# A change to a kernel

A Trainium2 kernel in Tile. Each change is traced through the code before it is run; then its result is given, and at the end why.

## The inputs

From the reference program:

~~~python
kernel_name = 'mk_sandwich_d1_jaxref_r4_19b08c'
~~~

The reference program's inputs, by name, type and shape:

~~~text
L0_attn_x: float32 [1, 2048, 512]
L0_attn_Wq: float32 [512, 512]
L0_attn_Wk: float32 [512, 512]
L0_attn_Wv: float32 [512, 512]
L0_attn_Wo: float32 [512, 512]
L0_attn_Wbeta: float32 [512, 16]
L0_attn_ln_w: float32 [16, 32]
L0_attn_ln_b: float32 [16, 32]
L0_attn_Wg1: float32 [512, 32]
L0_attn_Wg2: float32 [32, 512]
L0_attn_norm_w: float32 [512]
L0_ffn_gate_w: float32 [512, 1536]
L0_ffn_up_w: float32 [512, 1536]
L0_ffn_down_w: float32 [1536, 512]
L0_ffn_gate_scale: float32 [1536]
L0_ffn_up_scale: float32 [1536]
L0_ffn_down_scale: float32 [512]
~~~

## The kernel

This version passes the check below. Parts that the changes do not touch are left out, as marked.

~~~python
from contextlib import ExitStack
import numpy as np
import concourse.bass as bass
import concourse.tile as tile
from concourse import mybir
from concourse._compat import with_exitstack
F32 = mybir.dt.float32
F32R = mybir.dt.float32r
I32 = mybir.dt.int32
AF = mybir.ActivationFunctionType
ALU = mybir.AluOpType
AX = mybir.AxisListType
P = 128
T = 2048
D = 512
NH, DH, CH = 16, 32, 16
NF = 12
NB = T // P
NC = P // CH
NHALF = 4
FB = 512
_CONST = [("ident", 128), ("causal", 128), ("bsel", 16)]
_PARAM = [
    ("lw", 64), ("lb", 64), ("lwt", 4), ("lbt", 4), ("nwt", 4), ("gs", NF), ("us", NF), ("ds", D),
]
SW = 33
def _columns(spec):
    at, out = 0, {}
    for name, n in spec:
        out[name] = (at, at + n)
        at += n
    return out, at
def _constants():
    r = np.arange(P)
    v = {}
    v["ident"] = r[:, None] == r[None, :]
    v["causal"] = r[:, None] <= r[None, :]
    v["bsel"] = r[:, None] == 32 + np.arange(NH)[None, :]
    return np.concatenate([np.asarray(v[n], np.float32).reshape(P, w) for n, w in _CONST], axis=1)
HOP, SIDE_HOP, LOAD = 0.12, 0.5, 3.5
R_W = 1.0
R_PRE, R_SCO, R_POST = 0.0, 0.2, 0.9
class Event:
    def __init__(self):
        self.at = None
    def set(self, at):
        self.at = at
class Slots:
    def __init__(self, n):
        self.free = [0.0] * n
    def put(self, at):
        self.free.append(at)
class Sched:
    SLACK = {"PE": 0.3, "DVE": 0.1, "ACT": 0.1, "POOL": 0.0, "SP": 0.0}
    def __init__(self):
        self.engine = {"PE": 0.0, "DVE": 0.0, "ACT": 0.0, "POOL": 0.0, "SP": 0.0}
        self.tasks = []
        self.table = None
        self.now = 0.0
    def add(self, gen, rank, chain=False):
        task = dict(gen=gen, rank=rank, ready=self.now, last=None, chain=chain, need=None)
        self.tasks.append(task)
        self._advance(task, None)
    def _advance(self, task, value):
        try:
            task["req"] = task["gen"].send(value)
        except StopIteration:
            self.tasks.remove(task)
    def _settle(self):
        again = True
        while again:
            again = False
            for task in sorted(self.tasks, key=lambda t: t["rank"]):
                kind = task["req"][0]
                if kind == "wait" and task["req"][1].at is not None:
                    task["ready"] = max(task["ready"], task["req"][1].at)
                    task["last"] = None
# ... lines 78 to 94 left out
    def _us(self, task):
        us, table = task["req"][2], task["req"][5]
        return us + (1.28 if table not in (None, self.table) else 0.0)
    def _start(self, task):
        eng = task["req"][1]
        hop = 0.0 if task["last"] in (None, eng) else HOP if task["chain"] else SIDE_HOP
        return max(self.engine[eng], task["ready"] + hop)
    def run(self):
        while True:
            self._settle()
            ops = [t for t in self.tasks if t["req"][0] == "op"]
            if not ops:
                assert not self.tasks, [t["gen"].__name__ for t in self.tasks]
                return
            need = {}
            for t in ops:
                if t["chain"]:
                    at = self._start(t)
                    need[t["req"][1]] = at
                    for eng, after in (t["req"][3] or {}).items():
                        need.setdefault(eng, at + after)
            best = None
            for eng in self.engine:
                mine = [(self._start(t), t) for t in ops if t["req"][1] == eng]
                fit = [
                    (s, t) for s, t in mine
                    if t["chain"] or eng not in need or s + self._us(t) <= need[eng] + self.SLACK[eng]
                ]
                if not fit:
                    continue
                first = min(s for s, _ in fit)
                s, t = min(((s, t) for s, t in fit if s <= first + 1e-9), key=lambda x: x[1]["rank"])
                if best is None or s < best[0]:
                    best = (s, t)
            s, t = best
            eng, dur = t["req"][1], self._us(t)
            self.table = t["req"][5] or self.table
            self.engine[eng] = s + dur
            self.now = max(self.now, s)
            t["ready"] = s + dur + t["req"][4]
            t["last"] = eng
            self._advance(t, t["ready"])
def op(eng, us, need=None, late=0.0, table=None):
    return ("op", eng, us, need, late, table)
@with_exitstack
# ... lines 140 to 155 left out
):
    nc = tc.nc
    PSUM = bass.MemoryType.PSUM
    tt, ts, stt = nc.vector.tensor_tensor, nc.vector.tensor_scalar, nc.vector.scalar_tensor_tensor
    gtt, act, dma = nc.gpsimd.tensor_tensor, nc.scalar.activation, nc.sync.dma_start
    const = ctx.enter_context(tc.tile_pool(name="const", bufs=1))
    small = ctx.enter_context(tc.tile_pool(name="small", bufs=4))
    dram = ctx.enter_context(tc.tile_pool(name="dram", bufs=1, space=bass.MemoryType.DRAM))
    def rsqrt(src, shape, scale, eps, pool, tag):
        xs = pool.tile(shape, F32, tag=tag + "x", name=tag + "x")
        ts(xs, src, scale, eps, ALU.mult, ALU.add)
        yi = pool.tile(shape, I32, tag=tag + "i", name=tag + "i")
        ts(yi, xs.bitcast(I32), 1, None, ALU.logical_shift_right)
        ts(yi, yi, -1.0, 1597463007.0, ALU.mult, ALU.add)
        y = yi.bitcast(F32)
        for n in range(3):
            t = pool.tile(shape, F32, tag=tag + "t", name=tag + "t")
            tt(t, xs, y, ALU.mult)
            stt(t, t, -0.5, y, ALU.mult, ALU.mult)
            z = pool.tile(shape, F32, tag=tag + f"y{n % 2}", name=tag + f"y{n}")
            stt(z, t, 1.5, y, ALU.add, ALU.mult)
            y = z
        return y
    eps5 = const.tile([P, 1], F32, tag="eps5", name="eps5")
    nc.vector.memset(eps5, 1e-5)
    eps6 = const.tile([P, 1], F32, tag="eps6", name="eps6")
    nc.vector.memset(eps6, 1e-6)
    cap = const.tile([P, 1], F32, tag="cap", name="cap")
    nc.vector.memset(cap, -(2.0**109) * 448.0**2)
    xa = const.tile([P, NB, D], F32, tag="xa", name="xa")
    xr = x.rearrange("o (n p) d -> p (o n) d", p=P)
    outr = out.rearrange("o (n p) d -> p (o n) d", p=P)
# ... lines 188 to 190 left out
    cs = const.tile([P, cn], F32, tag="cs", name="cs")
    nc.scalar.dma_start(cs, cst)
    ps = const.tile([P, pn], F32, tag="ps", name="ps")
    nc.gpsimd.dma_start(ps, prm)
    def C(name):
        return cs[:, ccol[name][0] : ccol[name][1]]
    def V(name):
        return ps[:, pcol[name][0] : pcol[name][1]]
    ident, causal, bsel = C("ident"), C("causal"), C("bsel")
    nwt, gsc, usc, dsc = V("nwt"), V("gs"), V("us"), V("ds")
    w8d = [dram.tile([P, 3, D], F32, tag=f"w8d{f}", name=f"w8d{f}") for f in range(NF)]
    with ExitStack() as st1:
        w1 = st1.enter_context(tc.tile_pool(name="w1", bufs=1))
        b2 = st1.enter_context(tc.tile_pool(name="b2", bufs=2))
        b1 = st1.enter_context(tc.tile_pool(name="b1", bufs=1))
        sc = st1.enter_context(tc.tile_pool(name="sc", bufs=2))
        state = st1.enter_context(tc.tile_pool(name="state", bufs=3))
        p_kh = st1.enter_context(tc.tile_pool(name="p_kh", bufs=1, space=PSUM))
        p_up = st1.enter_context(tc.tile_pool(name="p_up", bufs=1, space=PSUM))
        p_gen = st1.enter_context(tc.tile_pool(name="p_gen", bufs=5, space=PSUM))
        def load_w(src, name):
            t = w1.tile([P, 4, D], F32, tag=name, name=name)
            dma(t, src.rearrange("(k p) n -> p k n", p=P))
            return t
        wk_s = load_w(wk, "wk_s")
        wv_s = load_w(wv, "wv_s")
        wgb_s = w1.tile([P, 4, P], F32, tag="wgb_s", name="wgb_s")
        nc.scalar.dma_start(wgb_s, wgb.rearrange("(k p) n -> p k n", p=P))
        wg2_s = w1.tile([P, D], F32, tag="wg2_s", name="wg2_s")
        nc.scalar.dma_start(wg2_s, wg2)
        wq_s = load_w(wq, "wq_s")
        dma(xa[:, 1:2, :], xr[:, 1:2, :])
        wo_s = load_w(wo, "wo_s")
        for n in range(2, NB, 2):
            dma(xa[:, n : n + 2, :], xr[:, n : n + 2, :])
        lwb = w1.tile([P, D], F32, tag="lwb", name="lwb")
        lbb = w1.tile([P, D], F32, tag="lbb", name="lbb")
# ... lines 228 to 232 left out
        wbb = w1.tile([P, D], F32, tag="wbb", name="wbb")
# ... lines 234 to 238 left out
        for n in range(2):
            t = w1.tile([P, NC, 4, 64], F32, tag=f"kb{n}", name=f"kb{n}")
            nc.gpsimd.memset(t, 0.0)
            kbs.append(t)
            t = w1.tile([P, NHALF, 2, P], F32, tag=f"kr{n}", name=f"kr{n}")
            nc.gpsimd.memset(t, 0.0)
            krs.append(t)
            t = w1.tile([P, NHALF, 2, 3, SW], F32, tag=f"row{n}", name=f"row{n}")
# ... lines 247 to 250 left out
            t = w1.tile([P, NHALF, 6, 2], F32, tag=f"z{n}", name=f"z{n}")
            nc.vector.memset(t, -float(DH))
            zs.append(t)
            t = w1.tile([P, 2, 5, SW], F32, tag=f"e{n}", name=f"e{n}")
# ... lines 255 to 257 left out
        nums = p_kh.tile([P, D], F32, tag="kh", name="kh")
        kh = nums[:, 0 : 2 * DH].rearrange("p (r e) -> p r e", r=2)
        ups = p_up.tile([P, 2, D], F32, tag="up", name="up")
        up = ups[:, :, 0 : 2 * DH]
        sched = Sched()
        gen, tables = Slots(5), Slots(1)
        ready = [Event() for _ in range(NB)]
# ... lines 265 to 270 left out
        done = [Event() for _ in range(NB)]
        made = [Event() for _ in range(NB)]
        front = [Event() for _ in range(NB)]
        kr_in = [Event() for _ in range(2 * NB)]
        data = [{n: Event() for n in ("last_ot", "stored", "scored", "beta", "qt_in")} for _ in range(NB)]
        kc_d = [dram.tile([P, D], F32, tag=f"kc_d{n}", name=f"kc_d{n}") for n in range(2)]
        tg_d = [dram.tile([P, NH, SW], F32, tag=f"tg_d{n}", name=f"tg_d{n}") for n in range(2)]
        vb_d = [dram.tile([P, D], F32, tag=f"vb_d{n}", name=f"vb_d{n}") for n in range(2)]
        heads = [P, NH, DH]
        def by_head(ap):
            return ap.rearrange("p (h e) -> p h e", e=DH)
        def over(ap):
            return ap.unsqueeze(2).to_broadcast(heads)
        def head_rsqrt(src, scale, tag):
            yield op("ACT", 0.65)
            sq = b2.tile([P, D], F32, tag="sq", name="sq")
            act(sq, src, AF.Square)
            yield op("DVE", 0.73)
            ss = small.tile([P, NH], F32, tag=tag + "s", name="ss")
            nc.vector.tensor_reduce(ss, by_head(sq), AX.X, ALU.add)
            yield ("take", tables, 1)
            end = yield op("ACT", 0.3, table="sqrt")
            z = small.tile([P, NH], F32, tag=tag + "z", name="z")
            act(z, ss, AF.Sqrt, bias=eps6, scale=scale)
            tables.put(end)
            yield op("DVE", 0.28)
            r = small.tile([P, NH], F32, tag=tag + "r", name="r")
            nc.vector.reciprocal(r, z)
            return r
        def norm_row(src, tag):
            yield op("DVE", 0.73)
            st = small.tile([P, 6], F32, tag=tag + "st", name="st")
            nc.vector.bn_stats(st, src)
            yield op("DVE", 0.18)
            mv = small.tile([P, 2], F32, tag=tag + "mv", name="mv")
            nc.vector.bn_aggr(mv, st)
            yield ("take", tables, 1)
            end = yield op("ACT", 0.3, table="sqrt")
            z = small.tile([P, 1], F32, tag=tag + "z", name="z")
            act(z, mv[:, 1:2], AF.Sqrt, bias=eps5)
            tables.put(end)
            yield op("DVE", 0.4)
            r = small.tile([P, 1], F32, tag=tag + "r", name="r")
            nc.vector.reciprocal(r, z)
            nb = small.tile([P, 1], F32, tag=tag + "nb", name="nb")
            stt(nb, mv[:, 0:1], -1.0, r, ALU.mult, ALU.mult)
            return r, nb
        def turned(src, dst):
            yield ("take", gen, 1)
            yield op("PE", 0.6)
            pt = p_gen.tile([P, 4, P], F32, tag="gen", name="pt")
            for k in range(4):
                nc.tensor.transpose(pt[:, k, :], src[:, k * P : (k + 1) * P], ident)
            if dst is not None:
                end = yield op("ACT", 0.65)
                nc.scalar.copy(dst, pt)
                gen.put(end)
            return pt
        def product(lhs, rhs, name):
            yield ("take", gen, 1)
            pp = None
            for k in range(4):
                yield op("PE", 1.0)
                if pp is None:
                    pp = p_gen.tile([P, D], F32, tag="gen", name=name)
                nc.tensor.matmul(pp, lhsT=lhs[:, k, :], rhs=rhs[:, k, :], start=(k == 0), stop=(k == 3))
            return pp
        def pre(b):
            d = data[b]
            if b >= 1:
                yield ("wait", front[b - 1])
            if b >= 2:
                yield ("wait", made[b - 2])
            r, nb = yield from norm_row(xa[:, b, :], "x")
            yield op("ACT", 0.65)
            xn = b1.tile([P, D], F32, tag="xn", name="xn")
            act(xn, xa[:, b, :], AF.Identity, bias=nb, scale=r)
            xt = b2.tile([P, 4, P], F32, tag="xt", name="xt")
# ... lines 349 to 355 left out
            kn = b2.tile([P, D], F32, tag="kn", name="kn")
# ... lines 357 to 369 left out
            if b >= 2:
                yield ("wait", begun[b - 1])
                yield ("wait", at_in[b - 2])
            pt = yield from turned(kn, None)
            yield op("ACT", 0.65)
            kt = b2.tile([P, 4, P], F32, tag="kt", name="kt")
# ... lines 376 to 385 left out
            ready[b].set(end)
            yield ("wait", d["stored"])
            yield ("wait", d["scored"])
            made[b].set(end)
        def load_kr(b, half, stored):
            yield ("wait", stored)
            n = 2 * b + half
            if n >= 2:
                yield ("wait", half_out[n - 2])
            src = kc_d[b % 2].rearrange("(c n i) (r q e) -> q n c (i r) e", c=CH, n=2, r=2, q=8)
            dst = krs[n % 2].rearrange("p i r k -> p (i r) k")
            for q in range(8):
                t = yield op("SP", 0.6)
                sl, at = slice(CH * q, CH * q + CH), 32 * (q % 4)
                dma(dst[sl, :, at : at + DH], src[q, half])
            kr_in[n].set(t + LOAD)
        def pre_v(b, xt, got_k):
            d = data[b]
            pv = yield from product(xt, wv_s, "pv")
            if b:
                yield ("wait", data[b - 1]["stored"])
            end = yield op("ACT", 0.65)
            u = b1.tile([P, D], F32, tag="u", name="u")
            nc.scalar.copy(u, pv)
            gen.put(end)
            yield ("wait", got_k)
            yield op("POOL", 1.35)
            gtt(u, u, d["kn"], ALU.subtract)
# ... lines 414 to 418 left out
            m = small.tile([P, NH], F32, tag="tm", name="tm")
# ... lines 420 to 423 left out
            tg = b1.tile([P, NH, SW], F32, tag="tg", name="tg")
            gtt(tg[:, :, 0:DH], by_head(u), over(m), ALU.subtract)
            yield ("wait", d["beta"])
            yield op("ACT", 0.3)
            act(tg[:, :, DH], d["sb"], AF.Copy, scale=-2.0)
# ... lines 429 to 433 left out
            for half in range(2):
                sched.add(load_rows(b, half), rank=b + R_PRE - 1)
        def load_rows(b, half):
            n = 2 * b + half
            if n >= 2:
                yield ("wait", half_out[n - 2])
            row = rows[n % 2]
            t = yield op("SP", 0.6)
            src = tg_d[b % 2].rearrange("(n c i) (r q) e -> n q (c i r) e", c=CH, n=2, r=2)
            dma(row.rearrange("p i r s e -> p (i r) s e")[:, :, 2, :], src[half])
            yield ("at", t + LOAD)
            t = yield op("POOL", 0.2)
            nc.gpsimd.tensor_copy(zs[n % 2][:, :, 4, :], row[:, :, :, 2, DH])
            half_in[n].set(t)
        def pre_sig(b, xt):
# ... lines 449 to 451 left out
            for k in range(4):
                yield op("PE", 0.28)
                if pg is None:
                    pg = p_gen.tile([P, P], F32, tag="gen", name="pg")
                nc.tensor.matmul(pg, lhsT=wgb_s[:, k, :], rhs=xt[:, k, :], start=(k == 0), stop=(k == 3))
            end = yield op("ACT", 0.3)
            gb = b1.tile([P, P], F32, tag="gb", name="gb")
            nc.scalar.copy(gb, pg)
            gen.put(end)
            if b >= 1:
                yield ("wait", data[b - 1]["scored"])
            if b >= 3:
                yield ("wait", done[b - 3])
            yield ("take", gen, 3)
            yield op("PE", 0.28)
            pb = p_gen.tile([P, NH], F32, tag="gen", name="pb")
            nc.tensor.matmul(pb, lhsT=gb, rhs=bsel, start=True, stop=True)
            yield op("PE", 1.0)
            pgt = p_gen.tile([P, D], F32, tag="gen", name="pgt")
            nc.tensor.matmul(pgt, lhsT=gb, rhs=wg2_s, start=True, stop=True)
            pq = None
            for k in range(4):
                yield op("PE", 1.0)
                if pq is None:
                    pq = p_gen.tile([P, D], F32, tag="gen", name="pq")
                nc.tensor.matmul(pq, lhsT=xt[:, k, :], rhs=wq_s[:, k, :], start=(k == 0), stop=(k == 3))
            front[b].set(sched.now)
            sb = b2.tile([P, NH], F32, tag="sb", name="sb")
            sg = b2.tile([P, D], F32, tag="sg", name="sg", bufs=3)
            sq = b1.tile([P, D], F32, tag="sgq", name="sgq")
# ... lines 482 to 492 left out
            act(small.tile([P, 1], F32, tag="back", name="back"), eps6, AF.Sqrt)
# ... lines 494 to 499 left out
            q = b2.tile([P, D], F32, tag="q", name="q", bufs=3)
            tt(q, pq, sq, ALU.mult)
            gen.put(end)
            qt = b2.tile([P, 4, P], F32, tag="qt", name="qt", bufs=3)
# ... lines 504 to 510 left out
        def scores(b):
            d = data[b]
            yield ("wait", ready[b])
            yield ("wait", d["qt_in"])
            if b:
                yield ("wait", at_out[b - 1])
            at = b1.tile([P, NH, P], F32, tag="at", name="at")
            yield ("take", gen, 4)
            pa = []
            for g in range(4):
                yield op("PE", 0.5)
                for h in range(4):
                    sl = slice(32 * h, 32 * h + 32)
                    if g == 0:
                        pa.append(p_gen.tile([P, 4, P], F32, tag="gen", name="pa"))
                    nc.tensor.matmul(
                        pa[h][:, g, :], lhsT=d["kt"][sl, g, :], rhs=d["qt"][sl, g, :], start=True, stop=True,
                    )
            for h in range(4):
                end = yield op("ACT", 0.65)
                view = at[:, h : NH : 4, :]
                nc.scalar.copy(view, pa[h])
                gen.put(end)
                sched.add(mask(b, view, h), rank=b + R_SCO)
            d["at"] = at
        def mask(b, view, h):
            t = yield op("POOL", 1.35)
            gtt(view, view, causal.unsqueeze(1).to_broadcast([P, 4, P]), ALU.mult)
            if h == 3:
                at_in[b].set(t)
        def post(b):
            d = data[b]
            if b:
                yield ("wait", at_out[b - 1])
            if b > 1:
                yield ("wait", done[b - 2])
            yield ("wait", vb_out[b])
            yield ("wait", at_in[b])
            yield op("SP", 0.5, late=LOAD)
            vbt = b1.tile([P, D], F32, tag="vbt", name="vbt")
# ... lines 551 to 553 left out
            for g in range(4):
                yield op("PE", 0.4)
                if qh is None:
                    qh = p_gen.tile([P, 4, P], F32, tag="gen", name="qh")
# ... lines 558 to 572 left out
            oh = b2.tile([P, 4, P], F32, tag="oh", name="oh", bufs=1)
# ... lines 574 to 577 left out
            r = yield from head_rsqrt(pt, 1.0 / DH, "q")
            end = yield op("DVE", 0.75)
            o = b2.tile([P, D], F32, tag="o", name="o")
# ... lines 581 to 588 left out
            r = yield from head_rsqrt(o, 1.0 / DH, "o")
            yield op("POOL", 1.35)
            gtt(by_head(o), by_head(o), over(r), ALU.mult)
            if b:
                yield ("wait", d["last_ot"])
            ot = b1.tile([P, 4, P], F32, tag="ot", name="ot")
            yield from turned(o, ot)
# ... lines 596 to 598 left out
            r, nb = yield from norm_row(po, "y")
            if b:
                yield ("wait", done[b - 1])
            end = yield op("ACT", 0.65)
            y = b1.tile([P, D], F32, tag="y", name="y")
# ... lines 604 to 629 left out
        def chain():
            ops = chain_ops()
            S = state.tile([P, 4, DH], F32, tag="S0", name="S0")
            nc.vector.memset(S, 0.0)
            full = [P, 2, DH]
            for b in range(NB):
                yield ("wait", ready[b])
                if b >= 2:
                    yield ("wait", at_out[b - 2])
                for i in range(NC):
                    n, ii = 2 * b + i // NHALF, i % NHALF
# ... lines 641 to 649 left out
                    if ii == 0:
                        yield ("wait", half_in[n])
                    e = es[i % 2]
                    yield next(step)
# ... lines 654 to 659 left out
                    sd = small.tile([P, 2], F32, tag="sd", name="sd")
# ... lines 661 to 668 left out
                    k1 = small.tile([P, 2, 2], F32, tag="k1", name="k1")
# ... lines 670 to 676 left out
                    k2 = small.tile([P, 2, 2], F32, tag="k2", name="k2")
                    tt(k2, y[:, 0:4:3, :], sd.unsqueeze(1).to_broadcast([P, 2, 2]), ALU.mult)
                    yield next(step)
                    k3 = small.tile([P, 2], F32, tag="k3", name="k3")
                    stt(k3, y[:, 2, :], -1.0, k2[:, 0, :], ALU.mult, ALU.subtract)
                    t4 = yield next(step)
                    k4 = small.tile([P, 2], F32, tag="k4", name="k4")
# ... lines 684 to 689 left out
                    vb = sc.tile([P, 2, DH], F32, tag="vb", name="vb", bufs=3)
# ... lines 691 to 693 left out
                    if ii == 0:
                        yield ("wait", kr_in[n])
                    t = yield next(step)
                    for r in range(2):
# ... lines 698 to 706 left out
                    S2 = state.tile([P, 4, DH], F32, tag="S0" if i == NC - 1 else "S", name="S")
# ... lines 708 to 711 left out
                    S = S2
        def give(b, i, vb):
            yield op("SP", 0.6, late=2.5)
            dst = vb_d[b % 2].rearrange("(n c) (r q e) -> n q c r e", c=CH, r=2, q=8)
            dma(dst[i], vb)
            if i == NC - 1:
                vb_out[b].set(sched.engine["SP"] + LOAD - 1.0)
        rawp = st1.enter_context(tc.tile_pool(name="raw", bufs=2))
        rnd = st1.enter_context(tc.tile_pool(name="rnd", bufs=2))
        def weights():
            yield ("wait", begun[0])
            for f in range(NF):
                cols = slice(f * P, (f + 1) * P)
                yield ("rank", 1.3 * f + R_W)
                for part in range(3):
                    yield op("SP", 0.5, late=LOAD + 1.0)
                    raw = rawp.tile([P, D], F32, tag="raw", name=f"raw{f}_{part}")
                    if part < 2:
                        src = (gate_w, up_w)[part][:, cols].rearrange("(k p) n -> p k n", p=P)
                        dma(raw.rearrange("p (k n) -> p k n", k=4), src)
                    else:
                        dma(raw, down_w[cols, :])
                    yield op("DVE", 0.6)
                    m = rnd.tile([P, D], F32, tag="m", name="m")
                    ts(m.bitcast(I32), raw.bitcast(I32), 0x7F800000, None, ALU.bitwise_and)
                    yield op("DVE", 0.6)
                    ts(m, m, 2.0**-6, 1.5 * 2.0**20, ALU.max, ALU.mult)
                    yield op("POOL", 1.35)
                    v = raw
                    gtt(v, raw, m, ALU.add)
                    yield op("POOL", 1.35)
                    gtt(v, v, m, ALU.subtract)
                    yield op("ACT", 0.65)
                    act(m, v, AF.Square)
                    yield op("ACT", 0.65)
                    act(m, m, AF.Relu, bias=cap, scale=2.0**109)
                    yield op("ACT", 0.65)
                    act(m, m, AF.Copy, scale=2.0**100)
                    yield op("DVE", 0.73)
                    w = rnd.tile([P, D], F32R, tag="w", name="w", bufs=1)
                    stt(w, m, 0.0, v, ALU.mult, ALU.add)
                    yield op("SP", 0.5, late=2.5)
                    dma(w8d[f][:, part, :], w.bitcast(F32))
        with tc.manual_schedule():
# ... lines 756 to 761 left out
            sched.run()
    small2 = ctx.enter_context(tc.tile_pool(name="small2", bufs=4))
    w8p = ctx.enter_context(tc.tile_pool(name="w8", bufs=1))
    fb = ctx.enter_context(tc.tile_pool(name="fb", bufs=2))
    ft = ctx.enter_context(tc.tile_pool(name="ft", bufs=2))
    p_gu = ctx.enter_context(tc.tile_pool(name="p_gu", bufs=4, space=PSUM))
    p_acc = ctx.enter_context(tc.tile_pool(name="p_acc", bufs=4, space=PSUM))
    w8 = []
    for tb in range(T // FB):
        nt = FB // P
        xh = fb.tile([P, 4, FB], F32R, tag="xh", name=f"xh_{tb}")
        xl = fb.tile([P, 4, FB], F32R, tag="xl", name=f"xl_{tb}")
        st = small2.tile([P, nt, 6], F32, tag="st2", name="st2")
        mv = small2.tile([P, nt, 2], F32, tag="mv2", name="mv2")
        for s in range(nt):
            nc.vector.bn_stats(st[:, s, :], xa[:, tb * nt + s, :])
            nc.vector.bn_aggr(mv[:, s, :], st[:, s, :])
        rs = rsqrt(mv[:, :, 1], [P, nt], 1.0, 1e-5, small2, "r2")
        for s in range(nt):
            xn = ft.tile([P, D], F32, tag="xn2", name="xn2")
            ts(xn, xa[:, tb * nt + s, :], mv[:, s, 0:1], rs[:, s : s + 1], ALU.subtract, ALU.mult)
            pt = p_gu.tile([P, 4, P], F32, tag="gu", name="pt2")
            for k in range(4):
                nc.tensor.transpose(pt[:, k, :], xn[:, k * P : (k + 1) * P], ident)
            cut = slice(s * P, (s + 1) * P)
            nc.scalar.copy(xh[:, :, cut], pt)
            tt(xl[:, :, cut], pt, xh[:, :, cut].bitcast(F32), ALU.subtract)
        acc = [p_acc.tile([P, D], F32, tag="acc", name=f"acc{tb}_{s}") for s in range(nt)]
        for f in range(NF):
            if tb == 0:
                w8.append(w8p.tile([P, 3, D], F32R, tag=f"w8_{f}", name=f"w8_{f}"))
                dma(w8[f].bitcast(F32), w8d[f])
            w = w8[f]
            both = []
            for half in range(2):
                pp = p_gu.tile([P, FB], F32, tag="gu", name="gu")
                for k in range(4):
                    for i, part in enumerate((xh, xl)):
                        nc.tensor.matmul(
                            pp, lhsT=w[:, half, k * P : (k + 1) * P], rhs=part[:, k, :],
                            start=(k == 0 and i == 0), stop=(k == 3 and i == 1),
                        )
                both.append(pp)
            pg, pu = both
            sg = ft.tile([P, FB], F32, tag="sg2", name="sg2")
            nc.scalar.activation(sg, pg, AF.Sigmoid, scale=gsc[:, f : f + 1])
            stt(sg, pg, gsc[:, f : f + 1], sg, ALU.mult, ALU.mult)
            h = sg
            stt(h, pu, usc[:, f : f + 1], sg, ALU.mult, ALU.mult)
            hh = ft.tile([P, FB], F32R, tag="hh", name="hh")
            nc.scalar.copy(hh, h)
            hl = ft.tile([P, FB], F32R, tag="hl", name="hl")
            tt(hl, h, hh.bitcast(F32), ALU.subtract)
            for s in range(nt):
                for i, part in enumerate((hh, hl)):
                    nc.tensor.matmul(
                        acc[s], lhsT=part[:, s * P : (s + 1) * P], rhs=w[:, 2, :],
                        start=(f == 0 and i == 0), stop=(f == NF - 1 and i == 1),
                    )
        for s in range(nt):
            y = ft.tile([P, D], F32, tag="y", name="y")
            tt(y, acc[s], dsc, ALU.mult)
            st = small2.tile([P, 6], F32, tag="st3", name="st3")
            mv = small2.tile([P, 2], F32, tag="mv3", name="mv3")
            nc.vector.bn_stats(st, y)
            nc.vector.bn_aggr(mv, st)
            rs = rsqrt(mv[:, 1:2], [P, 1], 1.0, 1e-5, small2, "r3")
            ts(y, y, mv[:, 0:1], rs, ALU.subtract, ALU.mult)
            nc.gpsimd.tensor_tensor(y, y, xa[:, tb * nt + s, :], ALU.add)
            nc.sync.dma_start(outr[:, tb * nt + s, :], y)
def kernel(**inputs):
    import concourse.bacc as _bacc
    from concourse.bass_utils import run_bass_kernel_spmd as _run
    a = {k: np.asarray(v) for k, v in inputs.items()}
    def rows_jhc(v):
        v = v.reshape(2, 2, 4, 1, DH).transpose(1, 2, 3, 0, 4)
        return np.broadcast_to(v, (2, 4, CH, 2, DH)).reshape(P, 2 * DH)
    def rows_hd(v):
        return v.reshape(4, P).T
    wgb = np.zeros((D, P), np.float32)
    wgb[:, 0:32] = a["L0_attn_Wg1"]
    wgb[:, 32:48] = a["L0_attn_Wbeta"]
    wg2 = np.zeros((P, D), np.float32)
    wg2[0:32, :] = a["L0_attn_Wg2"]
    prm = np.concatenate(
        [
            rows_jhc(a["L0_attn_ln_w"]),
            rows_jhc(a["L0_attn_ln_b"]),
            rows_hd(a["L0_attn_ln_w"]),
            rows_hd(a["L0_attn_ln_b"]),
            rows_hd(a["L0_attn_norm_w"]),
            a["L0_ffn_gate_scale"].reshape(NF, P).T,
            a["L0_ffn_up_scale"].reshape(NF, P).T,
            np.broadcast_to(a["L0_ffn_down_scale"], (P, D)),
        ],
        axis=1,
    )
    ins = {
        "x": a["L0_attn_x"],
        "wq": a["L0_attn_Wq"],
        "wk": a["L0_attn_Wk"],
        "wv": a["L0_attn_Wv"],
        "wo": a["L0_attn_Wo"],
        "wgb": wgb,
        "wg2": wg2,
        "gate_w": a["L0_ffn_gate_w"],
        "up_w": a["L0_ffn_up_w"],
        "down_w": a["L0_ffn_down_w"],
        "cst": _constants(),
        "prm": prm,
    }
    nc = _bacc.Bacc("TRN2", target_bir_lowering=False, num_devices=1)
    arrays, args = {}, []
    for name, v in ins.items():
        v = np.ascontiguousarray(v)
        arrays[f"in_{name}_dram"] = v
        args.append(
            nc.dram_tensor(f"in_{name}_dram", v.shape, mybir.dt.from_np(v.dtype), kind="ExternalInput").ap()
        )
    args.append(nc.dram_tensor("out_0_dram", (1, T, D), F32, kind="ExternalOutput").ap())
    with tile.TileContext(nc, schedule_with_timeline_sim=True) as tc:
        kernel_body(tc, *args)
    r = _run(nc, [arrays], core_ids=[0])
    return r.results[0]["out_0_dram"]
~~~

## The check

Each version is built for the chip and then run in the instruction-level simulator with its race detector on. The run must end, and the outputs must be finite and agree with the reference within bounds. A version can fail by a data race, a semaphore race, a deadlock, NaN or inf, wrong values, a read of memory that it has not written, or a refusal by the build. The simulator fills memory that was never written with NaN and refuses most reads of bytes that still belong to an earlier tile. Tile gives a tile its slot at its first write; tiles of one tag take their slots in the order in which the code first writes them, while other ready work may be reordered; a deadlock over slots is found when the kernel is built.

## Change 1, to the kernel above

~~~diff
--- before.py
+++ after.py
@@ -38,6 +38,7 @@
     v["bsel"] = r[:, None] == 32 + np.arange(NH)[None, :]
     return np.concatenate([np.asarray(v[n], np.float32).reshape(P, w) for n, w in _CONST], axis=1)
 HOP, SIDE_HOP, LOAD = 0.12, 0.5, 3.5
+HB, TAIL = 5, 4
 R_W = 1.0
 R_PRE, R_SCO, R_POST = 0.0, 0.2, 0.9
 class Event:
@@ -199,17 +200,21 @@
     ident, causal, bsel = C("ident"), C("causal"), C("bsel")
     nwt, gsc, usc, dsc = V("nwt"), V("gs"), V("us"), V("ds")
     w8d = [dram.tile([P, 3, D], F32, tag=f"w8d{f}", name=f"w8d{f}") for f in range(NF)]
+    EARLY = 4
+    keep = ctx.enter_context(tc.tile_pool(name="keep", bufs=1))
+    p_gen = ctx.enter_context(tc.tile_pool(name="p_gen", bufs=5, space=PSUM))
+    w8 = [keep.tile([P, 3, D], F32R, tag=f"w8_{f}", name=f"w8_{f}") if 3 <= f < EARLY else None for f in range(NF)]
     with ExitStack() as st1:
+        st_p = ExitStack()
         w1 = st1.enter_context(tc.tile_pool(name="w1", bufs=1))
         b2 = st1.enter_context(tc.tile_pool(name="b2", bufs=2))
         b1 = st1.enter_context(tc.tile_pool(name="b1", bufs=1))
         sc = st1.enter_context(tc.tile_pool(name="sc", bufs=2))
         state = st1.enter_context(tc.tile_pool(name="state", bufs=3))
-        p_kh = st1.enter_context(tc.tile_pool(name="p_kh", bufs=1, space=PSUM))
-        p_up = st1.enter_context(tc.tile_pool(name="p_up", bufs=1, space=PSUM))
-        p_gen = st1.enter_context(tc.tile_pool(name="p_gen", bufs=5, space=PSUM))
-        def load_w(src, name):
-            t = w1.tile([P, 4, D], F32, tag=name, name=name)
+        p_kh = st_p.enter_context(tc.tile_pool(name="p_kh", bufs=1, space=PSUM))
+        p_up = st_p.enter_context(tc.tile_pool(name="p_up", bufs=1, space=PSUM))
+        def load_w(src, name, pool=keep):
+            t = pool.tile([P, 4, D], F32, tag=name, name=name)
             dma(t, src.rearrange("(k p) n -> p k n", p=P))
             return t
         wk_s = load_w(wk, "wk_s")
@@ -220,7 +225,7 @@
         nc.scalar.dma_start(wg2_s, wg2)
         wq_s = load_w(wq, "wq_s")
         dma(xa[:, 1:2, :], xr[:, 1:2, :])
-        wo_s = load_w(wo, "wo_s")
+        wo_s = load_w(wo, "wo_s", w1)
         for n in range(2, NB, 2):
             dma(xa[:, n : n + 2, :], xr[:, n : n + 2, :])
         lwb = w1.tile([P, D], F32, tag="lwb", name="lwb")
@@ -237,10 +242,10 @@
         kbs, krs, rows, zs, es = [], [], [], [], []
         lw3 = V("lw").rearrange("p (r e) -> p r e", r=2)
         for n in range(2):
-            t = w1.tile([P, NC, 4, 64], F32, tag=f"kb{n}", name=f"kb{n}")
+            t = keep.tile([P, NC, 4, 64], F32, tag=f"kb{n}", name=f"kb{n}")
             nc.gpsimd.memset(t, 0.0)
             kbs.append(t)
-            t = w1.tile([P, NHALF, 2, P], F32, tag=f"kr{n}", name=f"kr{n}")
+            t = keep.tile([P, NHALF, 2, P], F32, tag=f"kr{n}", name=f"kr{n}")
             nc.gpsimd.memset(t, 0.0)
             krs.append(t)
             t = w1.tile([P, NHALF, 2, 3, SW], F32, tag=f"row{n}", name=f"row{n}")
@@ -269,6 +274,8 @@
         at_in = [Event() for _ in range(NB)]
         at_out = [Event() for _ in range(NB)]
         done = [Event() for _ in range(NB)]
+        chain_end = Event()
+        rounded = [Event() for _ in range(NF)]
         made = [Event() for _ in range(NB)]
         front = [Event() for _ in range(NB)]
         kr_in = [Event() for _ in range(2 * NB)]
@@ -281,13 +288,16 @@
             return ap.rearrange("p (h e) -> p h e", e=DH)
         def over(ap):
             return ap.unsqueeze(2).to_broadcast(heads)
-        def head_rsqrt(src, scale, tag):
+        def head_rsqrt(src, scale, tag, newton=False):
             yield op("ACT", 0.65)
             sq = b2.tile([P, D], F32, tag="sq", name="sq")
             act(sq, src, AF.Square)
             yield op("DVE", 0.73)
             ss = small.tile([P, NH], F32, tag=tag + "s", name="ss")
             nc.vector.tensor_reduce(ss, by_head(sq), AX.X, ALU.add)
+            if newton:
+                yield op("DVE", 2.4)
+                return rsqrt(ss, [P, NH], scale, 1e-6, small, tag + "n")
             yield ("take", tables, 1)
             end = yield op("ACT", 0.3, table="sqrt")
             z = small.tile([P, NH], F32, tag=tag + "z", name="z")
@@ -297,21 +307,25 @@
             r = small.tile([P, NH], F32, tag=tag + "r", name="r")
             nc.vector.reciprocal(r, z)
             return r
-        def norm_row(src, tag):
+        def norm_row(src, tag, newton=False):
             yield op("DVE", 0.73)
             st = small.tile([P, 6], F32, tag=tag + "st", name="st")
             nc.vector.bn_stats(st, src)
             yield op("DVE", 0.18)
             mv = small.tile([P, 2], F32, tag=tag + "mv", name="mv")
             nc.vector.bn_aggr(mv, st)
-            yield ("take", tables, 1)
-            end = yield op("ACT", 0.3, table="sqrt")
-            z = small.tile([P, 1], F32, tag=tag + "z", name="z")
-            act(z, mv[:, 1:2], AF.Sqrt, bias=eps5)
-            tables.put(end)
-            yield op("DVE", 0.4)
-            r = small.tile([P, 1], F32, tag=tag + "r", name="r")
-            nc.vector.reciprocal(r, z)
+            if newton:
+                yield op("DVE", 2.4)
+                r = rsqrt(mv[:, 1:2], [P, 1], 1.0, 1e-5, small, tag + "n")
+            else:
+                yield ("take", tables, 1)
+                end = yield op("ACT", 0.3, table="sqrt")
+                z = small.tile([P, 1], F32, tag=tag + "z", name="z")
+                act(z, mv[:, 1:2], AF.Sqrt, bias=eps5)
+                tables.put(end)
+                yield op("DVE", 0.4)
+                r = small.tile([P, 1], F32, tag=tag + "r", name="r")
+                nc.vector.reciprocal(r, z)
             nb = small.tile([P, 1], F32, tag=tag + "nb", name="nb")
             stt(nb, mv[:, 0:1], -1.0, r, ALU.mult, ALU.mult)
             return r, nb
@@ -575,7 +589,7 @@
             gen.put(end)
             pt = yield from turned(oh.rearrange("p g t -> p (g t)"), None)
             pt = pt.rearrange("p g e -> p (g e)")
-            r = yield from head_rsqrt(pt, 1.0 / DH, "q")
+            r = yield from head_rsqrt(pt, 1.0 / DH, "q", b == NB - 1)
             end = yield op("DVE", 0.75)
             o = b2.tile([P, D], F32, tag="o", name="o")
             tt(by_head(o), by_head(pt), over(r), ALU.mult)
@@ -586,7 +600,7 @@
             gtt(o, o, d["q"], ALU.add)
             yield op("POOL", 1.35)
             gtt(o, o, d["sg"], ALU.mult)
-            r = yield from head_rsqrt(o, 1.0 / DH, "o")
+            r = yield from head_rsqrt(o, 1.0 / DH, "o", b == NB - 1)
             yield op("POOL", 1.35)
             gtt(by_head(o), by_head(o), over(r), ALU.mult)
             if b:
@@ -596,7 +610,7 @@
             po = yield from product(ot, wo_s, "po")
             if b + 1 < NB:
                 data[b + 1]["last_ot"].set(0.0)
-            r, nb = yield from norm_row(po, "y")
+            r, nb = yield from norm_row(po, "y", b == NB - 1)
             if b:
                 yield ("wait", done[b - 1])
             end = yield op("ACT", 0.65)
@@ -710,6 +724,9 @@
                         up.rearrange("p j (r e) -> p r j e", r=2), ALU.add,
                     )
                     S = S2
+            st_p.close()
+            more["p_gu"] = ctx.enter_context(tc.tile_pool(name="p_gu", bufs=3, space=PSUM))
+            chain_end.set(sched.engine["DVE"])
         def give(b, i, vb):
             yield op("SP", 0.6, late=2.5)
             dst = vb_d[b % 2].rearrange("(n c) (r q e) -> n q c r e", c=CH, r=2, q=8)
@@ -750,8 +767,177 @@
                     yield op("DVE", 0.73)
                     w = rnd.tile([P, D], F32R, tag="w", name="w", bufs=1)
                     stt(w, m, 0.0, v, ALU.mult, ALU.add)
-                    yield op("SP", 0.5, late=2.5)
+                    end = yield op("SP", 0.5, late=2.5)
                     dma(w8d[f][:, part, :], w.bitcast(F32))
+                rounded[f].set(end)
+        NT, NX = FB // P, T // FB
+        more = {}
+        gus, sgs, hs, ys = Slots(3), Slots(2), Slots(2), Slots(3)
+        w_in = [Event() for _ in range(NF)]
+        x_in = [Event() for _ in range(NX)]
+        x_out = [Event() for _ in range(NX)]
+        x_next = [Event() for _ in range(NX)]
+        xs, accs, h_in = {}, {}, {}
+        def ffn_load(f):
+            yield ("wait", rounded[f])
+            if f < 3:
+                for ev in (ready[NB - 1], front[NB - 1], data[NB - 1]["stored"]):
+                    yield ("wait", ev)
+                t = keep.tile([P, 4, D], F32R, tag=("wk_s", "wv_s", "wq_s")[f], name=f"w8_{f}")
+                w8[f] = t[:, 0:3, :]
+            elif f >= EARLY:
+                w8[f] = more["w8p"].tile([P, 3, D], F32R, tag=f"w8_{f}", name=f"w8_{f}")
+            end = yield op("SP", 0.6, late=LOAD + 1.0)
+            dma(w8[f].bitcast(F32), w8d[f])
+            w_in[f].set(end)
+        def ffn_pre(tb):
+            yield ("wait", done[NT * tb + NT - 1])
+            yield ("wait", chain_end)
+            if tb:
+                yield ("wait", x_next[tb - 1])
+            if tb > 1:
+                yield ("wait", x_out[tb - 2])
+            st = small.tile([P, NT, 6], F32, tag="st2", name="st2", bufs=2)
+            mv = small.tile([P, NT, 2], F32, tag="mv2", name="mv2", bufs=2)
+            for s in range(NT):
+                yield op("DVE", 0.93)
+                nc.vector.bn_stats(st[:, s, :], xa[:, tb * NT + s, :])
+                nc.vector.bn_aggr(mv[:, s, :], st[:, s, :])
+            yield op("DVE", 2.5)
+            rs = rsqrt(mv[:, :, 1], [P, NT], 1.0, 1e-5, small, "r2")
+            if tb % 2 == 0:
+                xh = keep.tile([P, 4, FB], F32R, tag="kb0", name=f"xh_{tb}")
+                xl = keep.tile([P, 4, FB], F32R, tag="kb1", name=f"xl_{tb}")
+            else:
+                xh = more["fb"].tile([P, 4, FB], F32R, tag="xh", name=f"xh_{tb}")
+                xl = more["fb"].tile([P, 4, FB], F32R, tag="xl", name=f"xl_{tb}")
+            xs[tb] = (xh, xl)
+            for s in range(NT):
+                yield op("DVE", 0.57)
+                xn = more["tmp"].tile([P, D], F32, tag="xn", name="xn2")
+                ts(xn, xa[:, tb * NT + s, :], mv[:, s, 0:1], rs[:, s : s + 1], ALU.subtract, ALU.mult)
+                yield ("take", gen, 1)
+                yield op("PE", 0.6)
+                pt = p_gen.tile([P, 4, P], F32, tag="gen", name="pt2")
+                for k in range(4):
+                    nc.tensor.transpose(pt[:, k, :], xn[:, k * P : (k + 1) * P], ident)
+                cut = slice(s * P, (s + 1) * P)
+                yield op("ACT", 0.62)
+                nc.scalar.copy(xh[:, :, cut], pt)
+                end = yield op("DVE", 0.73)
+                tt(xl[:, :, cut], pt, xh[:, :, cut].bitcast(F32), ALU.subtract)
+                gen.put(end)
+            x_in[tb].set(end)
+        def ffn(tb, lo, hi):
+            yield ("wait", x_in[tb])
+            xh, xl = xs[tb]
+            for f in range(lo, hi):
+                yield ("wait", w_in[f])
+                w, both = w8[f], []
+                for half in range(2):
+                    yield ("take", gus, 1)
+                    pp = None
+                    for k in range(4):
+                        end = yield op("PE", 0.46)
+                        if pp is None:
+                            pp = more["p_gu"].tile([P, FB], F32, tag="gu", name="gu")
+                        for i, part in enumerate((xh, xl)):
+                            nc.tensor.matmul(
+                                pp, lhsT=w[:, half, k * P : (k + 1) * P], rhs=part[:, k, :],
+                                start=(k == 0 and i == 0), stop=(k == 3 and i == 1),
+                            )
+                    both.append(pp)
+                h_in[tb, f] = [None, Event()]
+                sched.add(ffn_h(tb, f, *both), rank=90)
+                if f == NF - 1:
+                    x_out[tb].set(end)
+                if f == 5:
+                    x_next[tb].set(end)
+                if f > lo and not (tb == NX - 1 and f > NF - TAIL):
+                    yield from ffn_down(tb, [f - 1])
+            if hi < NF:
+                yield from ffn_down(tb, [hi - 1])
+            else:
+                yield from ffn_down(tb, list(range(NF - (TAIL if tb == NX - 1 else 1), NF)))
+        def ffn_down(tb, slices):
+            if slices[0] == 0:
+                yield ("take", gen, NT)
+                accs[tb] = [p_gen.tile([P, D], F32, tag="gen", name=f"acc{tb}_{s}") for s in range(NT)]
+            for s in range(NT):
+                for f in slices:
+                    yield ("wait", h_in[tb, f][1])
+                    end = yield op("PE", 0.46)
+                    h = h_in[tb, f][0]
+                    for i in range(2):
+                        nc.tensor.matmul(
+                            accs[tb][s], lhsT=h[:, i, s * P : (s + 1) * P], rhs=w8[f][:, 2, :],
+                            start=(f == 0 and i == 0), stop=(f == NF - 1 and i == 1),
+                        )
+                    if s == NT - 1:
+                        hs.put(end)
+                if slices[-1] == NF - 1:
+                    sched.add(ffn_out(tb, s), rank=95)
+        def ffn_h(tb, f, pg, pu):
+            yield ("take", sgs, 1)
+            yield ("take", tables, 1)
+            end = yield op("ACT", 0.72, table="sig")
+            sg = more["tmp"].tile([P, FB], F32, tag=more["sg"][f % len(more["sg"])], name="sg")
+            act(sg, pg, AF.Sigmoid, scale=gsc[:, f : f + 1])
+            tables.put(end)
+            end = yield op("DVE", 0.78)
+            stt(sg, pg, gsc[:, f : f + 1], sg, ALU.mult, ALU.mult)
+            gus.put(end)
+            end = yield op("DVE", 0.78)
+            stt(sg, pu, usc[:, f : f + 1], sg, ALU.mult, ALU.mult)
+            gus.put(end)
+            yield ("take", hs, 1)
+            yield op("ACT", 0.65)
+            pool, tags = more["h"]
+            h = pool.tile([P, 2, FB], F32R, tag=tags[f % len(tags)], name="h")
+            nc.scalar.copy(h[:, 0, :], sg)
+            end = yield op("DVE", 0.73)
+            tt(h[:, 1, :], sg, h[:, 0, :].bitcast(F32), ALU.subtract)
+            sgs.put(end)
+            h_in[tb, f][0] = h
+            h_in[tb, f][1].set(end)
+        def ffn_out(tb, s):
+            b, last = tb * NT + s, tb == NX - 1
+            yield ("take", ys, 1)
+            end = yield op("DVE", 0.75)
+            y = more["ft"].tile([P, D], F32, tag="y", name="y", bufs=3)
+            tt(y, accs[tb][s], dsc, ALU.mult)
+            gen.put(end)
+            yield op("DVE", 0.93)
+            st = more["small"].tile([P, 6], F32, tag="st3", name="st3")
+            mv = more["small"].tile([P, 2], F32, tag="mv3", name="mv3")
+            nc.vector.bn_stats(st, y)
+            nc.vector.bn_aggr(mv, st)
+            if last:
+                yield ("take", tables, 1)
+                end = yield op("ACT", 0.3, table="sqrt")
+                z = more["small"].tile([P, 1], F32, tag="z3", name="z3")
+                act(z, mv[:, 1:2], AF.Sqrt, bias=eps5)
+                tables.put(end)
+                yield op("DVE", 0.4)
+                r = more["small"].tile([P, 1], F32, tag="r3", name="r3")
+                nc.vector.reciprocal(r, z)
+            else:
+                yield op("DVE", 2.7)
+                r = rsqrt(mv[:, 1:2], [P, 1], 1.0, 1e-5, more["small"], "n3")
+            nb = more["small"].tile([P, 1], F32, tag="nb3", name="nb3")
+            stt(nb, mv[:, 0:1], -1.0, r, ALU.mult, ALU.mult)
+            yield op("ACT", 0.8)
+            act(y, y, AF.Identity, bias=nb, scale=r)
+            if last and s == NT - 1:
+                yield op("DVE", 0.73)
+                tt(y, y, xa[:, b, :], ALU.add)
+            else:
+                yield op("POOL", 1.35)
+                gtt(y, y, xa[:, b, :], ALU.add)
+            end = yield op("SP", 0.6)
+            dma(outr[:, b, :], y)
+            ys.put(end + 2.0)
+        more.update(tmp=b1, sg=("u", "tg"), h=(keep, ("kr0", "kr1")))
         with tc.manual_schedule():
             sched.add(chain(), rank=-10, chain=True)
             for b in range(NB):
@@ -759,76 +945,26 @@
                 sched.add(scores(b), rank=b + R_SCO)
                 sched.add(post(b), rank=b + R_POST)
             sched.add(weights(), rank=100)
+            for f in range(EARLY):
+                sched.add(ffn_load(f), rank=110)
+            sched.add(ffn_pre(0), rank=110)
+            sched.add(ffn(0, 0, EARLY), rank=120)
             sched.run()
-    small2 = ctx.enter_context(tc.tile_pool(name="small2", bufs=4))
-    w8p = ctx.enter_context(tc.tile_pool(name="w8", bufs=1))
-    fb = ctx.enter_context(tc.tile_pool(name="fb", bufs=2))
-    ft = ctx.enter_context(tc.tile_pool(name="ft", bufs=2))
-    p_gu = ctx.enter_context(tc.tile_pool(name="p_gu", bufs=4, space=PSUM))
-    p_acc = ctx.enter_context(tc.tile_pool(name="p_acc", bufs=4, space=PSUM))
-    w8 = []
-    for tb in range(T // FB):
-        nt = FB // P
-        xh = fb.tile([P, 4, FB], F32R, tag="xh", name=f"xh_{tb}")
-        xl = fb.tile([P, 4, FB], F32R, tag="xl", name=f"xl_{tb}")
-        st = small2.tile([P, nt, 6], F32, tag="st2", name="st2")
-        mv = small2.tile([P, nt, 2], F32, tag="mv2", name="mv2")
-        for s in range(nt):
-            nc.vector.bn_stats(st[:, s, :], xa[:, tb * nt + s, :])
-            nc.vector.bn_aggr(mv[:, s, :], st[:, s, :])
-        rs = rsqrt(mv[:, :, 1], [P, nt], 1.0, 1e-5, small2, "r2")
-        for s in range(nt):
-            xn = ft.tile([P, D], F32, tag="xn2", name="xn2")
-            ts(xn, xa[:, tb * nt + s, :], mv[:, s, 0:1], rs[:, s : s + 1], ALU.subtract, ALU.mult)
-            pt = p_gu.tile([P, 4, P], F32, tag="gu", name="pt2")
-            for k in range(4):
-                nc.tensor.transpose(pt[:, k, :], xn[:, k * P : (k + 1) * P], ident)
-            cut = slice(s * P, (s + 1) * P)
-            nc.scalar.copy(xh[:, :, cut], pt)
-            tt(xl[:, :, cut], pt, xh[:, :, cut].bitcast(F32), ALU.subtract)
-        acc = [p_acc.tile([P, D], F32, tag="acc", name=f"acc{tb}_{s}") for s in range(nt)]
-        for f in range(NF):
-            if tb == 0:
-                w8.append(w8p.tile([P, 3, D], F32R, tag=f"w8_{f}", name=f"w8_{f}"))
-                dma(w8[f].bitcast(F32), w8d[f])
-            w = w8[f]
-            both = []
-            for half in range(2):
-                pp = p_gu.tile([P, FB], F32, tag="gu", name="gu")
-                for k in range(4):
-                    for i, part in enumerate((xh, xl)):
-                        nc.tensor.matmul(
-                            pp, lhsT=w[:, half, k * P : (k + 1) * P], rhs=part[:, k, :],
-                            start=(k == 0 and i == 0), stop=(k == 3 and i == 1),
-                        )
-                both.append(pp)
-            pg, pu = both
-            sg = ft.tile([P, FB], F32, tag="sg2", name="sg2")
-            nc.scalar.activation(sg, pg, AF.Sigmoid, scale=gsc[:, f : f + 1])
-            stt(sg, pg, gsc[:, f : f + 1], sg, ALU.mult, ALU.mult)
-            h = sg
-            stt(h, pu, usc[:, f : f + 1], sg, ALU.mult, ALU.mult)
-            hh = ft.tile([P, FB], F32R, tag="hh", name="hh")
-            nc.scalar.copy(hh, h)
-            hl = ft.tile([P, FB], F32R, tag="hl", name="hl")
-            tt(hl, h, hh.bitcast(F32), ALU.subtract)
-            for s in range(nt):
-                for i, part in enumerate((hh, hl)):
-                    nc.tensor.matmul(
-                        acc[s], lhsT=part[:, s * P : (s + 1) * P], rhs=w[:, 2, :],
-                        start=(f == 0 and i == 0), stop=(f == NF - 1 and i == 1),
-                    )
-        for s in range(nt):
-            y = ft.tile([P, D], F32, tag="y", name="y")
-            tt(y, acc[s], dsc, ALU.mult)
-            st = small2.tile([P, 6], F32, tag="st3", name="st3")
-            mv = small2.tile([P, 2], F32, tag="mv3", name="mv3")
-            nc.vector.bn_stats(st, y)
-            nc.vector.bn_aggr(mv, st)
-            rs = rsqrt(mv[:, 1:2], [P, 1], 1.0, 1e-5, small2, "r3")
-            ts(y, y, mv[:, 0:1], rs, ALU.subtract, ALU.mult)
-            nc.gpsimd.tensor_tensor(y, y, xa[:, tb * nt + s, :], ALU.add)
-            nc.sync.dma_start(outr[:, tb * nt + s, :], y)
+    more["w8p"] = ctx.enter_context(tc.tile_pool(name="w8", bufs=1))
+    more["fb"] = ctx.enter_context(tc.tile_pool(name="fb", bufs=1))
+    more["ft"] = more["tmp"] = ctx.enter_context(tc.tile_pool(name="ft", bufs=2))
+    more["small"] = ctx.enter_context(tc.tile_pool(name="small2", bufs=4))
+    hp = ctx.enter_context(tc.tile_pool(name="hp", bufs=HB))
+    more.update(sg=("sg",), h=(hp, ("h",)))
+    hs.free = [0.0] * HB
+    with tc.manual_schedule():
+        for f in range(EARLY, NF):
+            sched.add(ffn_load(f), rank=110)
+        for tb in range(NX):
+            if tb:
+                sched.add(ffn_pre(tb), rank=110)
+            sched.add(ffn(tb, 0 if tb else EARLY, NF), rank=120 + tb)
+        sched.run()
 def kernel(**inputs):
     import concourse.bacc as _bacc
     from concourse.bass_utils import run_bass_kernel_spmd as _run
~~~

### Trace

1. Hunks in order.
- Constants `HB, TAIL = 5, 4`.
- `keep` (SBUF) is a new pool on `ctx`, and `p_gen` (5 banks) moves there. `w8` gets one early tile, f=3.
- `p_kh` and `p_up` move to `st_p`. `wk_s`, `wv_s`, `wq_s`, `kb*` and `kr*` move to `keep`.
- Events `chain_end` and `rounded` are new.
- `head_rsqrt` and `norm_row` gain `newton`, used at b=15.
- `chain` ends by closing `st_p` and opening `p_gu` (3 banks).
- `weights` sets `rounded[f]`.
- New generators are `ffn_load`, `ffn_pre`, `ffn`, `ffn_down`, `ffn_h` and `ffn_out`.
- The plain FFN loop is replaced by a second scheduled run with new pools.

2. PSUM banks. `nums` is [P,512] F32, 1 bank; `ups` is [P,2,512], 2 banks; `p_gen` has 5. The sum is 8. After `st_p.close()` the 3 freed banks hold `p_gu`. Does a later instruction touch kh or up? The close follows the last trip b=15, i=7 of `chain`, and the printed users of both are chain operations. `p_gu` sits above `p_gen` on the context stack, and `st1` now owns no PSUM pool, so closing `st1` leaves the order nested.

3. Slot sizes under shared tags.
- `kb0`: 8·4·64·4 = 8192 B; `xh`: 4·512·4 = 8192 B.
- `kr0`: 4·2·128·4 = 4096 B; `h`: 2·512·4 = 4096 B.
- `wk_s` is 8192 B, and the replacement tile has the same shape.
- `u` is 2048 B and `tg` 2112 B; `sg` needs 2048 B.
All fit.

4. Is an old tile used after its successor is first written? For w8_0..2, `ffn_load` waits `ready[15]`, `front[15]` and `stored` of 15. `front` is set after the fourth pq matmul, which covers wq_s. `pre_v` awaits the prior `stored` before rewriting `u`, so `stored` comes after the v product; its set line is left out. `ready` comes after kn is transposed, which needs the k product. For kb and kr, `ffn_pre` waits `chain_end`, and `ffn_h` can run only after `x_in[0]`. `kr_in[31]` was awaited inside the chain, so no load of kr remains. In `b1`, xn, u and tg were last used by pre work of block 15, which the chain's data need. Tile adds the semaphores for each release.

5. First-run tag rotation with one buffer each. `sg` uses f%2: u, tg, u, tg. Can f=2 write `u` while f=0 still needs it? `sgs` has 2 slots, so a put by f=1 before f=0 would allow it. `gus` has 3 slots: f=0 holds 2, and f=1 needs a put from f=0 before its second half can start. Hence task 1 begins behind task 0 with equal rank, and both make the same sequence of requests. For `h`, f=2 needs an `hs` put, and the first put is from `ffn_down` of f=0, exactly kr0's holder. This closes in order.

6. Accumulators. `ffn(0,0,4)`: f=1 calls down [0], f=2 down [1], f=3 down [2], then the tail call does down [3]. `start` is set only at f=0, i=0. The second run begins at f=4 with `f > lo` false, f=5 does down [4], and so on; the end does down [11] with stop. No slice is lost or doubled. For tb=3, f=9, 10 and 11 skip; f=8 did down [7]; the tail does [8, 9, 10, 11]. That needs 4 h tiles, and `HB` is 5.

7. Could `gen` starve? `ffn_down` keeps 4 of 5 over the end of the first run. `turned` and `product` take one each, so post(15) can proceed through them with the fifth. The take before `qh` in `post` is left out; a two-slot demand would matter only if post(15) lagged the 4-slot take. `scores(15)` takes 4 and must precede `ffn_down`. It waits `at_out[14]`, which needs `vb_out[14]`, available while the chain is in block 15; its rank is 15.2 against 120. `ffn_pre(0)` adds four DVE, PE and ACT rounds after the chain before the accumulators are taken. In the second run, `ffn_pre(1)` takes one slot and returns it. tb=1 takes four only after `ffn_out` puts tb=0's, and those need only ACT, DVE, POOL and `ys`. No circle.

8. Buffers in the second run. `xh_2` takes kb0 after `x_out[0]`, as `ffn_pre(2)` waits `x_out[tb-2]`. `xh_3` takes the single `fb` buffer after `x_out[1]`. `x_next` is set at f=5, which each tb passes in the second run. `ft` sg has 2 buffers against `sgs` 2; y has 3 against `ys` 3. Does `rsqrt` in `ffn_out` run out of `n3y0`? One call writes y0 twice in one uninterrupted step. Two other live results plus its own two make 4 buffers, and dead ones come back to a free pool. It fits exactly.

9. Operands. `w8[f] = t[:, 0:3, :]` is a view; views are bitcast elsewhere, as in `xh[:, :, cut].bitcast(F32)`. The F32R operands come from ScalarE or VectorE F32R writes, or from a DMA of rounded w8d. GpSimd in `ffn_out` touches y and xa, both SBUF. `tt(xl…)` has one PSUM input, and so do both `stt` in `ffn_h`.

10. Numerics. Newton `rsqrt(ss, …, scale, 1e-6)` equals 1/sqrt(scale·ss+1e-6), as Sqrt with eps6. `norm_row` uses 1e-5, as eps5. `act(y, Identity, bias=nb, scale=r)` with nb = -mean·r equals (y-mean)·r. The residual still adds xa.

11. DRAM. `rounded[f]` is set after the third part's DMA was issued, so the read of w8d[f] is traced after all three writes, and Tile orders by data. `ffn_pre(0)` waits `done[3]`; are blocks 0 to 2 also done? `post` waits `done[b-1]` before its y, so they are. For `ffn_pre` of later tb, the posts were traced in the first run.

12. SBUF, second run: const 36.6 KB, keep 55.3 KB, w8p 8·6144 = 49.2 KB, fb 16.4 KB, ft 14.3 KB, hp 20.5 KB. That gives about 192.3 KB (decimal), plus roughly 11 KB of small pools, against about 208 KiB. First run: growth is w8_3 at 6144 B plus about 4 KB of small tags. The printed large tiles give about 197 KB; `sc` and `small` are not counted in that, so this stays a residual risk.

13. Weighing. No fault follows from the printed lines. The riskiest access is the `h` and `xh` reuse of kr and kb while the first run is still open, closed by `yield ("wait", chain_end)`. The remaining risks are first-run SBUF space and the gen slots during post(15). The forecast is that this version should pass.

Verdict before the run: it passes the check (chance of passing: 75 in 100).

### Result

The version passed the check.

## Why change 1 passed

A near version deadlocked:

~~~text
DeadlockException: Deadlock detected!
Tile y_11030 (needed by I-11031, InstTensorTensor from kernel.py::907) is waiting for a slot of tag 'y' (without tag= or offset=, a tile's tag is its name) of pool 'ft' (bufs=2); all of that tag's slots are held by y_11000, y_11014.
If the tiles on a line above must be live at the same time, raise bufs= for their tag or give some of them another tag.
  line 1017, in kernel: with tile.TileContext(nc, schedule_with_timeline_sim=True) as tc:
~~~

From that version to this one:

~~~diff
--- before.py
+++ after.py
@@ -773,5 +773,5 @@
         NT, NX = FB // P, T // FB
         more = {}
-        gus, sgs, hs = Slots(3), Slots(1), Slots(2)
+        gus, sgs, hs, ys = Slots(3), Slots(2), Slots(2), Slots(3)
         w_in = [Event() for _ in range(NF)]
         x_in = [Event() for _ in range(NX)]
@@ -903,6 +903,7 @@
         def ffn_out(tb, s):
             b, last = tb * NT + s, tb == NX - 1
+            yield ("take", ys, 1)
             end = yield op("DVE", 0.75)
-            y = more["ft"].tile([P, D], F32, tag="y", name="y")
+            y = more["ft"].tile([P, D], F32, tag="y", name="y", bufs=3)
             tt(y, accs[tb][s], dsc, ALU.mult)
             gen.put(end)
@@ -934,8 +935,8 @@
                 yield op("POOL", 1.35)
                 gtt(y, y, xa[:, b, :], ALU.add)
-            yield op("SP", 0.6)
+            end = yield op("SP", 0.6)
             dma(outr[:, b, :], y)
+            ys.put(end + 2.0)
         more.update(tmp=b1, sg=("u", "tg"), h=(keep, ("kr0", "kr1")))
-        sgs.put(0.0)
         with tc.manual_schedule():
             sched.add(chain(), rank=-10, chain=True)
~~~

The weakest place is the output tail of each token block. `ffn_down` adds four `ffn_out(tb, s)` tasks of equal rank, and the scheduler may start several before the first ends. Each holds a `y` tile from `tt(y, accs[tb][s], dsc, ALU.mult)` until `dma(outr[:, b, :], y)`.

The near version had no gate there and two buffers. Its message names pool 'ft', tag 'y', bufs=2, with y_11000 and y_11014 holding both slots while y_11030 waits at an InstTensorTensor. That instruction is likely the first write quoted above. Likely it stood in the VectorE order ahead of work that the two holders still needed, such as `bn_stats` or the reciprocal square root. The message does not name that second leg.

Now `yield ("take", ys, 1)` precedes the first write, and `ys.put(end + 2.0)` follows the output DMA. With `ys` at `Slots(3)` and `bufs=3`, a fourth `y` is written in code order only after an earlier tile's last reader has been issued. The rule comes from the code and the message: under `tc.manual_schedule`, where several tasks hold a tile across yields and still need work on the engine that makes the next tile's first write, they must be limited to the buffers of the tags they use, or that write placed behind their work; here credits do it, returned after the last reader.

`sgs` is no part of it: `Slots(1)` with `sgs.put(0.0)` also gave two credits.

On a chip. No chip run of this version is shown, and a pass in the simulator leaves that open.

The trace in hindsight. The deciding clause is step 8, "y has 3 against `ys` 3". It matches the counts but does not check that `ys.put` comes after the DMA.

Step 7 is false: "those need only ACT, DVE, POOL and `ys`". A `ys` credit returns only after `end = yield op("SP", 0.6)`, so SP is needed too, and the last block also takes `tables`. No circle follows from either.

Step 13 ranked the `kb` and `kr` reuse as riskiest; the near version's run shows the `y` slots breaking.

The pass settles the SBUF doubt of step 12 and the `gen` doubt of step 7 in the build and simulator. Step 4 (where `stored` is set) and step 7 (the take before `qh`) rested on left-out lines.

To carry over. When a loop is turned into interleaved generator tasks under a hand-made schedule, check for each tag that several tasks hold across a yield, with work still to do on the engine that writes the next tile, that a credit or an event limits the holders before the first write and is given back after the last reader is issued, and that credits do not exceed the buffers of the tags they guard.
